# A change to a kernel

A Trainium2 kernel in raw Bass. Each change is traced through the code before it is run; then its result is given, and at the end why.

## The inputs

From the reference program:

~~~python
kernel_name = 'mk_adj_resnorm_d4_adj_r2_4a8c3d'
~~~

The reference program's inputs, by name, type and shape:

~~~text
x: float32 [1354, 64]
adj: int32 [1354, 1354]
L0_gnn_fc_w: float32 [128, 64]
L0_gnn_fc_b: float32 [64]
L0_gnn_attn_w: float32 [64, 1]
L0_gnn_attn_b: float32 [1]
L2_gnn_Qw: float32 [64, 512]
L2_gnn_Qb: float32 [512]
L2_gnn_Kw: float32 [64, 512]
L2_gnn_Kb: float32 [512]
L2_gnn_Vw: float32 [64, 512]
L2_gnn_Vb: float32 [512]
L2_gnn_a: float32 [8, 1024, 8]
L2_gnn_Pw: float32 [512, 64]
L2_gnn_Pb: float32 [64]
L3_gnn_W: float32 [64, 64]
L3_gnn_a: float32 [128, 1]
~~~

## The kernel

This version passes the check below. Parts that the changes do not touch are left out, as marked.

~~~python
from contextlib import ExitStack
import numpy as np
import concourse.bass as bass
from concourse import mybir
from concourse.alu_op_type import AluOpType as ALU
ACT = mybir.ActivationFunctionType
F32 = mybir.dt.float32
BF16 = mybir.dt.bfloat16
I32 = mybir.dt.int32
U16 = mybir.dt.uint16
X_AXIS = mybir.AxisListType.X
P = 128
N, D = 1354, 64
T = -(-N // P)
NP = T * P
LAST = N - (T - 1) * P
H = 8
DH = H * D
EPS = 1e-5
CHUNKS = [(c, min(512, N - c)) for c in range(0, N, 512)]
PADDED = [(c, min(512, NP - c)) for c in range(0, NP, 512)]
HALF = N // 2
GROUPS = [(0, 4), (4, 8), (8, T)]
W0 = 3 * D + 1
W2 = D + 1
W3 = D + 3
STAGES = 5
TA = 7
def rows_of(t):
    return LAST if t == T - 1 else P
def graph_kernel(nc, x, adj, fc_w, fc_b, attn_w, attn_b, Qw, Qb, Kw, Kb, Vw, Vb, a, Pw, Pb, W, a3, out):
    with ExitStack() as ctx:
        def sb(name, shape, dt=F32):
            return ctx.enter_context(nc.sbuf_tensor(name, shape, dt))
        def sem(name):
            return ctx.enter_context(nc.semaphore(name))
        AT = sb("AT", [P, T, NP], BF16)
        Z = sb("Z", [P, T, N])
        Zflat = Z[:, :, :].rearrange("p t n -> p (t n)")
# ... lines 40 to 46 stand in the diff
        CEN = sb("CEN", [P, T, D])
        SQ = sb("SQ", [P, T, D])
        STAT = sb("STAT", [P, 8, T])
        XT = sb("XT", [W2, NP])
        NUMT = sb("NUMT", [W2, NP])
        TERMS = sb("TERMS", [P, N], BF16)
# ... lines 53 to 57 left out
        VST = [sb(f"VST{i}", [P, T, W2]) for i in range(2)]
        B0 = sb("B0", [P, T, H])
        NEGC = sb("NEGC", [P, H])
        AB = Z[0:4 * H, T - 1, :]
        R1 = Z[0:4 * H, T - 2, :]
        MID = Z[0:4 * H, T - 3, :].bitcast(BF16)[:, 0:N]
        WH = sb("WH", [P, T, W3])
        IDF = sb("IDF", [P, P])
        IDB = sb("IDB", [P, P], BF16)
        ONES = sb("ONES", [P, P])
        QS, KS = ROW0[0][0:W2, 0:DH], ROW0[0][0:W2, DH:2 * DH]
        VS = ROW0[1][0:W2, 0:DH]
        QKT = ROW0[1][:, DH:DH + 8 * W2].rearrange("p (c d) -> p c d", d=W2)
        VWT = VST[0][0:D, 0:H, :]
# ... lines 72 to 78 stand in the diff
        WA3 = sb("WA3", [D, 2])
        FREP = sb("FREP", [D, P])
        FC1 = sb("FC1", [W2, D])
# ... lines 82 to 86 left out
        PBB = sb("PBB", [P, D])
        SC = sb("SC", [P, 3, T])
        WROW = sb("WROW", [P, T])
        MX = sb("MX", [4 * H, 4])
        MXR = sb("MXR", [4 * H, P])
        G2 = sb("G2", [P, 3, 2 * H])
# ... lines 93 to 100 stand in the diff
        PS = ctx.enter_context(nc.psum_tensor("PS", [P, 8, 512], F32))
        PSflat = PS[:, :, :].rearrange("p b n -> p (b n)")
        PSN = PSflat[:, 0:3072].rearrange("p (t n) -> p t n", n=256)
        PSTR = PSflat[:, 3072:4096].bitcast(BF16)
        ACC = PSflat[:, 0:N]
        ZP = PSflat[:, 1536:1536 + N]
        MISC = PSflat[:, 3072:4096]
        def two_banks(bank, width):
            return (PS[:, bank, 0:TA * width].rearrange("p (t n) -> p t n", n=width),
# ... lines 110 to 116 stand in the diff
        consts, x_pad, idents, an_pads = sem("consts"), sem("x_pad"), sem("idents"), sem("an_pads")
        terms_set, sel_step, lhs_set, b1_in = sem("terms_set"), sem("sel_step"), sem("lhs_set"), sem("b1_in")
        hi_ready, mid_ready, lo_ready, r1_ready = sem("hi_ready"), sem("mid_ready"), sem("lo_ready"), sem("r1_ready")
        x0t_mm, x0t_sb, wts_mm, wts_sb = sem("x0t_mm"), sem("x0t_sb"), sem("wts_mm"), sem("wts_sb")
        fold_mm, fold_sb, hid_mm = sem("fold_mm"), sem("fold_sb"), sem("hid_mm")
        score_dif, score_exp = sem("score_dif"), sem("score_exp")
        xs_ready, an_ready, at_mm, at_lo, at_hi = sem("xs_ready"), sem("an_ready"), sem("at_mm"), sem("at_lo"), sem("at_hi")
        sum0_mm, sum1_mm = sem("sum0_mm"), sem("sum1_mm")
# ... lines 125 to 136 stand in the diff
        waits_done = sem("waits_done")
        p3_ready, acc3_mm, acc3_sb, num3_mm = sem("p3_ready"), sem("acc3_mm"), sem("acc3_sb"), sem("num3_mm")
        elu_in, elu_exp, out_done = sem("elu_in"), sem("elu_exp"), sem("out_done")
        block = ctx.enter_context(nc.Block())
        @block.sync
        def _(sp):
            sp.wait_ge(x_pad, 1)
            sp.dma_start(X[0][:, 0:T - 1, :], x[0:(T - 1) * P, :].rearrange("(t p) d -> p t d", p=P)).then_inc(x_in, 16)
            sp.dma_start(X[0][0:LAST, T - 1, :], x[(T - 1) * P:N, :]).then_inc(x_in, 16)
            for t in range(T):
                if t >= STAGES:
                    sp.wait_ge(an_ready, t - STAGES + 1)
                sp.dma_start(STAGE[0:rows_of(t), t % STAGES, :], adj[t * P:t * P + rows_of(t), :]).then_inc(adj_in[t], 16)
            sp.wait_ge(lhs_set, H)
            for n, (c, w) in enumerate(CHUNKS):
# ... lines 152 to 161 stand in the diff
            def alone(ins, signal):
                count[signal.name] = count.get(signal.name, 0) + 1
                ins.then_inc(signal, 1)
                pool.wait_ge(signal, count[signal.name])
            alone(nc.gpsimd.memset(X[0][:, T - 1, :], 0.0), x_pad)
# ... lines 167 to 174 left out
            for dst, weight, bias in ((QS, Qw, Qb), (KS, Kw, Kb), (VS, Vw, Vb)):
                pool.dma_start(dst[0:D, :], weight).then_inc(w_in, 16)
                pool.dma_start(dst[D:W2, :], bias.unsqueeze(0)).then_inc(w_in, 16)
# ... lines 178 to 181 left out
                pool.dma_start(AW[:, :, k, :], a[k].rearrange("(c p) h -> p c h", p=P)).then_inc(w_in, 16)
            pool.dma_start(PBB[:, :], Pb.partition_broadcast(P)).then_inc(pb_in, 16)
# ... lines 184 to 205 stand in the diff
            act.dma_start(FC1[D:W2, :], fc_b.unsqueeze(0)).then_inc(wb_in, 16)
            act.dma_start(FC2[:, :], fc_w[D:2 * D, :]).then_inc(wb_in, 16)
# ... lines 208 to 210 left out
            nc.scalar.activation(XT[0:D, :], PSflat[0:D, 0:NP], ACT.Copy).then_inc(x0t_sb, 1)
# ... lines 212 to 226 left out
            nc.scalar.activation(AT[:, 8:T, (T - 1) * P:NP], PSTR[:, 8 * P:T * P].rearrange("p (j i) -> p j i", i=P), ACT.Copy).then_inc(at_hi, 1)
# ... lines 228 to 231 left out
            for half in range(2):
                ins = nc.scalar.activation(VWT[:, 4 * half:4 * half + 4, :], PS[0:D, half, 0:4 * W2].rearrange("p (h d) -> p h d", d=W2), ACT.Copy)
            ins.then_inc(wts_sb, 1)
            act.wait_ge(fold_mm, 1)
            nc.scalar.activation(W32[:, :], PS[0:W2, 3, 0:4 * H], ACT.Copy)
# ... lines 237 to 261 stand in the diff
                if reused:
                    act.wait_ge(p_used, (h - 1) * T + t + 1)
                act.sem_inc(waits_done, 1)
                nc.scalar.activation(Z[:, t, :], ROW0[par][:, :], ACT.Identity, bias=B0[:, t, bass.ds(h, 1)]).then_inc(z0_ready, 1)
            def exp(h, t):
                act.wait_ge(leaky_ready, h * T + t + 1)
                act.sem_inc(waits_done, 1)
                nc.scalar.activation(Z[:, t, :], Z[:, t, :], ACT.Exp, bias=NEGC[:, bass.ds(h, 1)]).then_inc(p_ready, 1)
# ... lines 270 to 273 left out
            def head(h, par, first, last):
                for t in range(T):
# ... lines 276 to 283 left out
                    elif not first:
                        exp(h - 1, T - 2 + t)
                    if t == 1 and not first:
                        val_copy(h, par)
# ... lines 288 to 298 stand in the diff
                head(2 * pair + 2, 0, False, False)
            head(H - 1, 1, False, True)
# ... lines 301 to 321 stand in the diff
            chain = sem("dve_chain")
            def link(ins):
                done[0] += 1
                ins.then_inc(chain, 1)
                dve.wait_ge(chain, done[0])
            def wide(ap, n):
                return ap.unsqueeze(2).to_broadcast([P, n, D])
            def thirds(src, dst, lo, hi):
                link(nc.vector.tensor_copy(dst[:, lo:hi, 0:D], src[:, lo:hi, :]))
# ... lines 331 to 351 stand in the diff
            dve.wait_ge(x0t_sb, 1)
            nc.vector.tensor_scalar(X1R[:, :], ONES[0:D, :], XT[0:D, 1:2], None, ALU.mult).then_inc(x1_rows, 1)
            dve.wait_ge(hid_mm, 1)
            link(nc.vector.tensor_copy(NEIGH[:, :], PS[:, 5, 0:D]))
            link(nc.vector.tensor_tensor(CEN[:, :, :], PSflat[:, 3 * 512:3 * 512 + T * D].rearrange("p (t d) -> p t d", d=D), NEIGH[:, :].unsqueeze(1).to_broadcast([P, T, D]), ALU.add))
            link(nc.vector.scalar_tensor_tensor(SQ[:, :, :], CEN[:, :, :], 0.01, CEN[:, :, :], ALU.mult, ALU.max))
            dve.wait_ge(atw_in, 32)
            link(nc.vector.tensor_tensor(CEN[:, :, :], SQ[:, :, :], ATW[:, :].unsqueeze(1).to_broadcast([P, T, D]), ALU.mult))
            link(nc.vector.tensor_reduce(SC[:, 1, :], CEN[:, :, :], X_AXIS, ALU.add))
# ... lines 361 to 367 stand in the diff
                link(nc.vector.tensor_tensor(RDEN[:, lo:hi], PSN[:, lo:hi, W0 - 1], WROW[:, lo:hi], ALU.mult))
# ... lines 369 to 418 stand in the diff
                dve.sem_inc(tiles_picked, 1)
                nc.vector.copy_predicated(Z[:, t, :], AT[:, t, 0:N].bitcast(U16), ZP).then_inc(z_ready, 1)
            def leaky(h, t):
                dve.wait_ge(z_ready, h * T + t + 1)
                nc.vector.scalar_tensor_tensor(Z[:, t, :], Z[:, t, :], 0.2, Z[:, t, :], ALU.mult, ALU.max).then_inc(leaky_ready, 1)
            def normalise_head(h, first):
                dve.wait_ge(num_mm, h + 1)
# ... lines 426 to 435 stand in the diff
                    if t > 0:
                        leaky(h, t - 1)
                    elif nth > 0:
                        leaky(h - 1, T - 1)
                    if t == 5 and nth > 0:
                        normalise_head(h - 1, nth == 1)
            head(0, 0)
            head(1, 1)
# ... lines 444 to 485 stand in the diff
            pe.wait_ge(idents, 3)
            pe.wait_ge(x_in, 32)
            for t in range(T):
                ins = tr(PSflat[0:D, t * P:(t + 1) * P], X[0][:, t, :], IDF[:, :])
            ins.then_inc(x0t_mm, 1)
            pe.wait_ge(x0t_sb, 1)
            pe.wait_ge(wb_in, 3 * 16)
            pe.wait_ge(consts, 1)
# ... lines 494 to 502 left out
            def sums(it, width, signal):
                xs = XS[0] if width == W0 else XS[1]
                for j in range(T):
                    ins = mm(PSN[:, bass.ds(it, 1), 0:width].rearrange("p a n -> p (a n)"),
                             AT[:, j, bass.ds(it * P, P)], xs[:, j, 0:width], start=j == 0, stop=j == T - 1)
                ins.then_inc(signal, 1)
# ... lines 509 to 535 left out
            for h in range(H):
                ins = mm(PS[0:W2, 6, h * D:(h + 1) * D], VWT[:, h, :], PWS[:, h, :], start=True, stop=True)
            ins.then_inc(fold_mm, 1)
            pe.wait_ge(fold_sb, 1)
            pe.wait_ge(x_ready, len(GROUPS))
# ... lines 541 to 579 stand in the diff
                             TERMS[:, c:c + w], start=True, stop=True)
                ins.then_inc(z1_mm, 1)
            def weigh(h, t, par, first):
                k = rows_of(t)
                if t == 0:
                    pe.wait_ge(val_sb, h + 1)
                pe.wait_ge(p_ready, h * T + t + 1)
                for n, (c, w) in enumerate(CHUNKS):
                    if t == 0 and not first:
                        pe.wait_ge(acc_sb, 3 * (h - 1) + n + 1)
                    ins = mm(ACC[0:W2, c:c + w], VST[par][0:k, t, :], Z[0:k, t, c:c + w], start=t == 0, stop=t == T - 1)
                    if t == T - 1:
                        ins.then_inc(acc_mm, 1)
                    if n == len(CHUNKS) - 1 and t < T - 1:
                        ins.then_inc(p_used, 1)
                if t == T - 1:
                    pe.sem_inc(p_used, 1)
            def sums_back(h):
                pe.wait_ge(acc_sb, 3 * h + 3)
                for t in range(T):
                    ins = tr(v_block(t), NUMT[:, t * P:(t + 1) * P], IDF[0:W2, 0:W2])
                ins.then_inc(num_mm, 1)
            def head(h, par, first, last):
                for t in range(T):
                    pe.wait_ge(z_ready, h * T + t + 1)
                    if t < T - 1:
# ... lines 606 to 664 stand in the diff
                for c, w in CHUNKS:
# ... lines 666 to 675 stand in the diff
    import concourse.bacc as _bacc
    from concourse.bass_utils import run_bass_kernel_spmd as _run
    nc = _bacc.Bacc("TRN2", target_bir_lowering=False, num_devices=1)
    arrays, args = {}, []
    for name in _INS:
        arr = np.ascontiguousarray(inputs[name])
        arrays[f"in_{name}_dram"] = arr
        args.append(nc.dram_tensor(f"in_{name}_dram", arr.shape, mybir.dt.from_np(arr.dtype), kind="ExternalInput").ap())
    args.append(nc.dram_tensor("out_dram", (N, D), F32, kind="ExternalOutput").ap())
# ... lines 685 to 687 left out
~~~

## The check

Each version is built for the chip and then run in the instruction-level simulator with its race detector on. The run must end, and the outputs must be finite and agree with the reference within bounds. A version can fail by a data race, a semaphore race, a deadlock, NaN or inf, wrong values, a read of memory that it has not written, or a refusal by the build. The simulator fills memory that was never written with NaN and refuses most reads of bytes that still belong to an earlier tile.

## Change 1, to the kernel above

~~~diff
--- before.py
+++ after.py
@@ -40,7 +40,8 @@
         AN_WORDS = T * NP // 2
         AN = Zflat[:, 0:AN_WORDS].bitcast(BF16).rearrange("p (t n) -> p t n", t=T)
         STAGE = Zflat[:, AN_WORDS:AN_WORDS + STAGES * N].bitcast(I32).rearrange("p (s n) -> p s n", s=STAGES)
-        X = [sb(f"X{i}", [P, T, D]) for i in range(4)]
+        X = [sb(f"X{i}", [P, T, D]) for i in range(3)]
+        X.append(X[0])
         XS = [sb(f"XS{i}", [P, T, W0], BF16) for i in range(2)]
         RES = sb("RES", [P, T, D])
         Y = sb("Y", [P, T, D])
@@ -72,7 +73,8 @@
         PWS = VST[1][0:D, 0:H, 0:D]
         AW = sb("AW", [P, 8, 2, H])
         W32 = sb("W32", [W2, 4 * H])
-        VP = sb("VP", [W2, H, W2])
+        VP = sb("VP", [W2, DH])
+        VALL = sb("VALL", [P, T, DH])
         W3S = sb("W3S", [W2, W3])
         A3 = sb("A3", [D, 2])
         WT = sb("WT", [D, D])
@@ -93,8 +95,9 @@
         RDEN = sb("RDEN", [P, T])
         NRM = sb("NRM", [P, T, D])
         MX3 = sb("MX3", [P, 3])
-        MX3T = sb("MX3T", [3, P + 1])
-        C3 = sb("C3", [P, 5])
+        MX3T = sb("MX3T", [2, P + 1])
+        NEG3 = sb("NEG3", [P, 2])
+        C3 = sb("C3", [P, 2])
         R3 = ROW0[0]
         S3 = sb("S3", [P, T])
         V3 = sb("V3", [P, T])
@@ -110,7 +113,9 @@
                     PS[:, bank + 1, 0:(T - TA) * width].rearrange("p (t n) -> p t n", n=width),
                     lambda t: PS[:, bank + t // TA, t % TA * width:t % TA * width + width])
         VA, VB, v_block = two_banks(6, W2)
-        WHA, WHB, wh_block = two_banks(3, W3)
+        def group_bank(bank, n, width):
+            tiles = GROUPS[n][1] - GROUPS[n][0]
+            return PS[:, bank + n, 0:tiles * width].rearrange("p (t n) -> p t n", n=width)
         x_in, w_in, wb_in = sem("x_in"), sem("w_in"), sem("wb_in")
         adj_in = [sem(f"adj_in{t}") for t in range(T)]
         w3_zero = sem("w3_zero")
@@ -125,12 +130,13 @@
         var_ready, rstd_ready, x_ready = sem("var_ready"), sem("rstd_ready"), sem("x_ready")
         xt_mm, xt_sb = sem("xt_mm"), sem("xt_sb")
         ab_mm, ab_sb = sem("ab_mm"), sem("ab_sb")
-        b0_mm, mxr_ready, max_mm, guards = sem("b0_mm"), sem("mxr_ready"), sem("max_mm"), sem("guards")
-        row_mm, row_sb, val_mm, val_sb = sem("row_mm"), sem("row_sb"), sem("val_mm"), sem("val_sb")
+        b0_mm, b0_sb, mxr_ready, max_mm, guards = sem("b0_mm"), sem("b0_sb"), sem("mxr_ready"), sem("max_mm"), sem("guards")
+        row_mm, row_sb, val_mm, vall_sb, val_sb = sem("row_mm"), sem("row_sb"), sem("val_mm"), sem("vall_sb"), sem("val_sb")
+        val_ones, num_read, last_mm = sem("val_ones"), sem("num_read"), sem("last_mm")
         tiles_picked = sem("tiles_picked")
         z0_ready, z1_mm, z_ready = sem("z0_ready"), sem("z1_mm"), sem("z_ready")
         leaky_ready, p_ready, p_used = sem("leaky_ready"), sem("p_ready"), sem("p_used")
-        acc_mm, acc_sb, num_mm, num_added, norm_step = sem("acc_mm"), sem("acc_sb"), sem("num_mm"), sem("num_added"), sem("norm_step")
+        acc_mm, acc_sb, num_mm, num_added, y_ready = sem("acc_mm"), sem("acc_sb"), sem("num_mm"), sem("num_added"), sem("y_ready")
         wh_mm, wh_sb, guard3 = sem("wh_mm"), sem("wh_sb"), sem("guard3")
         f_rows, f_mm, max3_ready, max3_mm = sem("f_rows"), sem("f_mm"), sem("max3_ready"), sem("max3_mm")
         v3_exp, r3_exp, pb_in, atw_in, x1_rows = sem("v3_exp"), sem("r3_exp"), sem("pb_in"), sem("atw_in"), sem("x1_rows")
@@ -152,10 +158,12 @@
                 for s, ready in enumerate((hi_ready, mid_ready, lo_ready)):
                     sp.wait_ge(ready, n + 1)
                     sp.dma_start(LHS1[96 + s:97 + s, :, c:c + w], TERMS[32 * s + 3 * H:32 * s + 4 * H, c:c + w]).then_inc(b1_in, 16)
-            sp.wait_ge(x_ready, 3 * len(GROUPS) + 1)
-            sp.dma_start(out[0:(T - 1) * P, :].rearrange("(t p) d -> p t d", p=P), Y[:, 0:T - 1, :]).then_inc(out_done, 16)
+            for n, (lo, hi) in enumerate(GROUPS):
+                whole = min(hi, T - 1)
+                sp.wait_ge(x_ready, 3 * len(GROUPS) + n + 1)
+                sp.dma_start(out[lo * P:whole * P, :].rearrange("(t p) d -> p t d", p=P), Y[:, lo:whole, :]).then_inc(out_done, 16)
             sp.dma_start(out[(T - 1) * P:N, :], Y[0:LAST, T - 1, :]).then_inc(out_done, 16)
-            sp.wait_ge(out_done, 32)
+            sp.wait_ge(out_done, (len(GROUPS) + 1) * 16)
         @block.gpsimd
         def _(pool):
             count = {}
@@ -184,22 +192,24 @@
             alone(nc.gpsimd.memset(W3S[:, :], 0.0), w3_zero)
             pool.dma_start(W3S[0:D, 0:D], W).then_inc(w_in, 16)
             alone(nc.gpsimd.memset(W3S[D:W2, D:D + 1], 1.0), consts)
-            alone(nc.gpsimd.memset(VP[:, :, D:W2], 0.0), consts)
-            alone(nc.gpsimd.memset(VP[D:W2, :, D:W2], 1.0), consts)
             alone(nc.gpsimd.memset(TERMS[96:P, :], 1.0), terms_set)
             for k in range(2):
                 alone(nc.gpsimd.tensor_tensor(SELF[:, k, :], IDF[:, k * H:(k + 1) * H], IDF[:, 32 + k * H:32 + (k + 1) * H], ALU.add), sel_step)
                 alone(nc.gpsimd.tensor_tensor(SEL[:, k, :], SELF[:, k, :], IDF[:, 64 + k * H:64 + (k + 1) * H], ALU.add), sel_step)
             alone(nc.gpsimd.tensor_copy(PICK0[:, :, :], SEL[:, 0, :].unsqueeze(2).to_broadcast([P, H, P])), terms_set)
-            for n in range(3 * len(GROUPS) + 1):
+            for n in range(4 * len(GROUPS)):
+                if n == len(GROUPS):
+                    pool.wait_ge(fold_mm, 1)
+                    for values in VST:
+                        alone(nc.gpsimd.memset(values[:, :, D:W2], 1.0), val_ones)
                 if n == 2 * len(GROUPS):
-                    for h in range(H):
-                        pool.wait_ge(norm_step, 2 * h + 2)
+                    pool.wait_ge(y_ready, 1)
+                    for h in range(H - 1):
+                        pool.wait_ge(num_read, 2 * h + 2)
                         alone(nc.gpsimd.tensor_tensor(Y[:, :, :], Y[:, :, :], NRM[:, :, :], ALU.add), num_added)
-                g = GROUPS[n % len(GROUPS)] if n < 3 * len(GROUPS) else (0, T)
+                lo, hi = GROUPS[n % len(GROUPS)]
                 pool.wait_ge(var_ready, n + 1)
-                alone(nc.gpsimd.tensor_tensor(STAT[:, 3, g[0]:g[1]], STAT[:, 2, g[0]:g[1]], STAT[:, 7, g[0]:g[1]],
-                                              ALU.pow), rstd_ready)
+                alone(nc.gpsimd.tensor_tensor(STAT[:, 3, lo:hi], STAT[:, 2, lo:hi], STAT[:, 7, lo:hi], ALU.pow), rstd_ready)
         @block.scalar
         def _(act):
             act.dma_start(FC1[0:D, :], fc_w[0:D, :]).then_inc(wb_in, 16)
@@ -237,25 +247,29 @@
             nc.scalar.activation(W3S[0:D, D + 1:D + 2], PS[0:D, 3, 65:66], ACT.Copy)
             nc.scalar.activation(W3S[0:D, D + 2:D + 3], PS[0:D, 3, 64:65], ACT.Copy)
             nc.scalar.activation(WA3[:, :], PS[0:D, 3, 64:66], ACT.Copy)
-            nc.scalar.activation(VP[:, :, 0:D], PS[0:W2, 6, :].rearrange("p (h d) -> p h d", d=D), ACT.Copy).then_inc(fold_sb, 1)
+            nc.scalar.activation(VP[:, :], PS[0:W2, 6, :], ACT.Copy).then_inc(fold_sb, 1)
             def xt_copy(layer, n):
                 lo, hi = GROUPS[n]
                 act.wait_ge(xt_mm, layer * len(GROUPS) + n + 1)
                 nc.scalar.activation(XT[0:D, lo * P:hi * P], PS[0:D, 6 + n % 2, 0:(hi - lo) * P], ACT.Copy).then_inc(xt_sb, 1)
-            for n, (c, w) in enumerate(CHUNKS):
-                xt_copy(0, n)
+            def vall_copy(lo, hi):
+                for t in range(lo, hi):
+                    act.wait_ge(val_mm, t + 1)
+                    nc.scalar.activation(VALL[:, t, :], PS[:, 1 + t % 2, :], ACT.Copy).then_inc(vall_sb, 1)
+            def ab_copy(n):
+                c, w = CHUNKS[n]
                 act.wait_ge(ab_mm, n + 1)
-                nc.scalar.activation(AB[:, c:c + w], PSflat[0:4 * H, c:c + w], ACT.Copy).then_inc(ab_sb, 1)
-            for n, (c, w) in enumerate(CHUNKS):
+                nc.scalar.activation(AB[:, c:c + w], PS[0:4 * H, 0, 0:w], ACT.Copy)
+                nc.scalar.activation(TERMS[0:32, c:c + w], PS[0:4 * H, 0, 0:w], ACT.Copy).then_inc(hi_ready, 1)
+            def mid_copy(n):
+                c, w = CHUNKS[n]
                 act.wait_ge(r1_ready, n + 1)
                 nc.scalar.activation(TERMS[32:64, c:c + w], R1[:, c:c + w], ACT.Copy).then_inc(mid_ready, 1)
             def row_copy(h, half, par):
                 act.wait_ge(row_mm, 2 * h + half + 1)
                 nc.scalar.activation(ROW0[par][:, half * HALF:(half + 1) * HALF], MISC[:, 0:HALF], ACT.Copy).then_inc(row_sb, 1)
             def val_copy(h, par):
-                act.wait_ge(val_mm, h + 1)
-                nc.scalar.activation(VST[par][:, 0:TA, :], VA, ACT.Copy)
-                nc.scalar.activation(VST[par][:, TA:T, :], VB, ACT.Copy).then_inc(val_sb, 1)
+                nc.scalar.activation(VST[par][:, :, 0:D], VALL[:, :, bass.ds(h * D, D)], ACT.Copy).then_inc(val_sb, 1)
             def z0(h, t, par, reused):
                 if t == 0:
                     act.wait_ge(row_sb, 2 * h + 2)
@@ -288,11 +302,27 @@
                     if not last:
                         if t in (7, 8):
                             row_copy(h + 1, t - 7, 1 - par)
-            val_copy(0, 0)
+            xt_copy(0, 0)
+            ab_copy(0)
+            xt_copy(0, 1)
+            ab_copy(1)
+            mid_copy(0)
+            xt_copy(0, 2)
+            ab_copy(2)
+            vall_copy(0, 2)
+            mid_copy(1)
+            vall_copy(2, 5)
+            mid_copy(2)
+            vall_copy(5, 8)
             row_copy(0, 0, 0)
             row_copy(0, 1, 0)
+            act.wait_ge(b0_sb, 1)
+            z0(0, 0, 0, False)
+            vall_copy(8, T)
+            act.wait_ge(vall_sb, T)
+            act.wait_ge(val_ones, len(VST))
+            val_copy(0, 0)
             act.wait_ge(guards, 1)
-            z0(0, 0, 0, False)
             head(0, 0, True, False)
             with act.Fori(0, H // 2 - 1) as pair:
                 head(2 * pair + 1, 1, False, False)
@@ -301,21 +331,21 @@
             exp(H - 1, T - 2)
             exp(H - 1, T - 1)
             sums_copy(H - 1)
-            for n in range(len(GROUPS)):
+            for n, (lo, hi) in enumerate(GROUPS):
                 xt_copy(1, n)
-            act.wait_ge(wh_mm, 1)
-            nc.scalar.activation(WH[:, 0:TA, :], WHA, ACT.Copy)
-            nc.scalar.activation(WH[:, TA:T, :], WHB, ACT.Copy).then_inc(wh_sb, 1)
+                act.wait_ge(wh_mm, n + 1)
+                nc.scalar.activation(WH[:, lo:hi, :], group_bank(3, n, W3), ACT.Copy).then_inc(wh_sb, 1)
             act.wait_ge(guard3, 1)
-            nc.scalar.activation(V3[:, :], WH[:, :, D + 1], ACT.Exp, bias=C3[:, 4:5]).then_inc(v3_exp, 1)
-            nc.scalar.activation(S3[:, :], WH[:, :, D + 1], ACT.Exp, bias=C3[:, 3:4], scale=-0.8)
+            nc.scalar.activation(V3[:, :], WH[:, :, D + 1], ACT.Exp, bias=C3[:, 0:1]).then_inc(v3_exp, 1)
+            nc.scalar.activation(S3[:, :], WH[:, :, D + 1], ACT.Exp, bias=C3[:, 1:2], scale=-0.8)
             act.wait_ge(f_mm, 1)
-            nc.scalar.activation(R3[:, :], ACC, ACT.Exp, bias=C3[:, 3:4], scale=0.8).then_inc(r3_exp, 1)
+            nc.scalar.activation(R3[:, :], ACC, ACT.Exp, bias=C3[:, 1:2], scale=0.8).then_inc(r3_exp, 1)
             for n, (c, w) in enumerate(CHUNKS):
                 act.wait_ge(acc3_mm, n + 1)
                 nc.scalar.activation(NUMT[:, c:c + w], ZP[0:W2, c:c + w], ACT.Copy).then_inc(acc3_sb, 1)
-            act.wait_ge(elu_in, 1)
-            nc.scalar.activation(SQ[:, :, :], CEN[:, :, :], ACT.Exp).then_inc(elu_exp, 1)
+            for n, (lo, hi) in enumerate(GROUPS):
+                act.wait_ge(elu_in, n + 1)
+                nc.scalar.activation(SQ[:, lo:hi, :], CEN[:, lo:hi, :], ACT.Exp).then_inc(elu_exp, 1)
         @block.vector
         def _(dve):
             done = [0]
@@ -331,21 +361,33 @@
                 link(nc.vector.tensor_tensor(RES[:, lo:hi, :], src[:, lo:hi, :], dst[:, lo:hi, 0:D], ALU.subtract))
                 link(nc.vector.tensor_copy(dst[:, lo:hi, D:2 * D], RES[:, lo:hi, :]))
                 return nc.vector.tensor_tensor(dst[:, lo:hi, 2 * D:3 * D], RES[:, lo:hi, :], dst[:, lo:hi, D:2 * D], ALU.subtract)
+            def tick(ins):
+                done[0] += 1
+                ins.then_inc(chain, 1)
+                return done[0]
             norms = [0]
-            def layer_norm(src, dst, lo, hi):
-                n = hi - lo
-                link(nc.vector.tensor_reduce(STAT[:, 0, lo:hi], src[:, lo:hi, :], X_AXIS, ALU.add))
-                link(nc.vector.tensor_scalar(STAT[:, 1, lo:hi], STAT[:, 0, lo:hi], 1.0 / D, None, ALU.mult))
-                link(nc.vector.tensor_tensor(CEN[:, lo:hi, :], src[:, lo:hi, :], wide(STAT[:, 1, lo:hi], n), ALU.subtract))
-                link(nc.vector.tensor_tensor(SQ[:, lo:hi, :], CEN[:, lo:hi, :], CEN[:, lo:hi, :], ALU.mult))
-                link(nc.vector.tensor_reduce(STAT[:, 4, lo:hi], SQ[:, lo:hi, :], X_AXIS, ALU.add))
-                nc.vector.tensor_scalar(STAT[:, 2, lo:hi], STAT[:, 4, lo:hi], 1.0 / D, EPS, ALU.mult, ALU.add).then_inc(var_ready, 1)
+            def var_of(src, groups, last):
+                def step(op):
+                    for g in groups:
+                        dve.wait_ge(chain, last[g])
+                        last[g] = tick(op(*g))
+                step(lambda lo, hi: nc.vector.tensor_reduce(STAT[:, 0, lo:hi], src[:, lo:hi, :], X_AXIS, ALU.add))
+                step(lambda lo, hi: nc.vector.scalar_tensor_tensor(CEN[:, lo:hi, :], wide(STAT[:, 0, lo:hi], hi - lo), -1.0 / D,
+                                                                   src[:, lo:hi, :], ALU.mult, ALU.add))
+                step(lambda lo, hi: nc.vector.tensor_tensor(SQ[:, lo:hi, :], CEN[:, lo:hi, :], CEN[:, lo:hi, :], ALU.mult))
+                step(lambda lo, hi: nc.vector.tensor_reduce(STAT[:, 4, lo:hi], SQ[:, lo:hi, :], X_AXIS, ALU.add))
+                for lo, hi in groups:
+                    dve.wait_ge(chain, last[lo, hi])
+                    nc.vector.tensor_scalar(STAT[:, 2, lo:hi], STAT[:, 4, lo:hi], 1.0 / D, EPS, ALU.mult, ALU.add).then_inc(var_ready, 1)
+            def scaled(dst, lo, hi):
                 norms[0] += 1
                 dve.wait_ge(rstd_ready, norms[0])
-                return nc.vector.tensor_tensor(dst[:, lo:hi, :], CEN[:, lo:hi, :], wide(STAT[:, 3, lo:hi], n), ALU.mult)
+                return nc.vector.tensor_tensor(dst[:, lo:hi, :], CEN[:, lo:hi, :], wide(STAT[:, 3, lo:hi], hi - lo), ALU.mult)
             def sum_thirds(dst, lo, hi):
                 link(nc.vector.tensor_reduce(dst[:, lo:hi, :], PSN[:, lo:hi, 0:3 * D].rearrange("p t (s d) -> p t d s", s=3), X_AXIS, ALU.add))
             link(nc.vector.memset(STAT[:, 7, :], -0.5))
+            nc.vector.memset(NEG3[:, 0:1], -1.0)
+            nc.vector.memset(NEG3[:, 1:2], -0.8)
             link(nc.vector.memset(NUMT[:, :], 1.0))
             dve.wait_ge(x_in, 32)
             thirds(X[0], XS[0], 0, T).then_inc(xs_ready, 1)
@@ -361,7 +403,7 @@
             link(nc.vector.tensor_scalar(SC[:, 0, :], SC[:, 1, :], ATB[:, 0:1], None, ALU.add))
             link(nc.vector.tensor_tensor(SC[:, 1, :], SC[:, 0, :], SC[:, 0, :], ALU.max))
             nc.vector.tensor_tensor(SC[:, 2, :], SC[:, 0, :], SC[:, 1, :], ALU.subtract).then_inc(score_dif, 1)
-            def layer0(lo, hi):
+            def sums0(lo, hi):
                 n = hi - lo
                 dve.wait_ge(sum0_mm, hi)
                 sum_thirds(NRM, lo, hi)
@@ -369,50 +411,61 @@
                 link(nc.vector.reciprocal(STAT[:, 5, lo:hi], RDEN[:, lo:hi]))
                 link(nc.vector.tensor_tensor(STAT[:, 6, lo:hi], STAT[:, 5, lo:hi], WROW[:, lo:hi], ALU.mult))
                 link(nc.vector.tensor_tensor(NRM[:, lo:hi, :], NRM[:, lo:hi, :], wide(STAT[:, 6, lo:hi], n), ALU.mult))
-                link(nc.vector.tensor_tensor(Y[:, lo:hi, :], NRM[:, lo:hi, :], X[0][:, lo:hi, :], ALU.add))
-                link(layer_norm(Y, X[1], lo, hi))
+                return tick(nc.vector.tensor_tensor(Y[:, lo:hi, :], NRM[:, lo:hi, :], X[0][:, lo:hi, :], ALU.add))
+            def input1(lo, hi):
+                link(scaled(X[1], lo, hi))
                 thirds(X[1], XS[1], lo, hi).then_inc(x_ready, 1)
             for t in range(T):
-                if t == 4:
-                    dve.wait_ge(score_exp, 1)
                 dve.wait_ge(at_mm, t + 1)
                 nc.vector.tensor_copy(AT[:, 0:8, t * P:(t + 1) * P], PSTR[:, 0:8 * P].rearrange("p (j i) -> p j i", i=P)).then_inc(at_lo, 1)
-                for lo, hi in GROUPS[:-1]:
-                    if t == hi:
-                        layer0(lo, hi)
-            layer0(*GROUPS[-1])
+                for g in GROUPS[:-1]:
+                    if t == g[1]:
+                        dve.wait_ge(score_exp, 1)
+                        written = sums0(*g)
+                    if t == g[1] + 1:
+                        var_of(Y, [g], {g: written})
+                    if t == g[1] + 2:
+                        input1(*g)
+            last = GROUPS[-1]
+            written = sums0(*last)
+            var_of(Y, [last], {last: written})
+            input1(*last)
+            def sums1(lo, hi):
+                dve.wait_ge(sum1_mm, hi)
+                sum_thirds(NRM, lo, hi)
+                return tick(nc.vector.scalar_tensor_tensor(Y[:, lo:hi, :], X[1][:, lo:hi, :], 2.0, NRM[:, lo:hi, :], ALU.mult, ALU.add))
             def ab_thirds(n):
                 c, w = CHUNKS[n]
-                dve.wait_ge(ab_sb, n + 1)
-                nc.vector.tensor_copy(TERMS[0:32, c:c + w], AB[:, c:c + w]).then_inc(hi_ready, 1)
                 dve.wait_ge(hi_ready, n + 1)
                 nc.vector.tensor_tensor(R1[:, c:c + w], AB[:, c:c + w], TERMS[0:32, c:c + w], ALU.subtract).then_inc(r1_ready, 1)
+                nc.vector.tensor_reduce(MX[:, n:n + 1], AB[:, c:c + w], X_AXIS, ALU.max)
                 dve.wait_ge(r1_ready, n + 1)
                 link(nc.vector.tensor_copy(MID[:, c:c + w], R1[:, c:c + w]))
                 nc.vector.tensor_tensor(TERMS[64:96, c:c + w], R1[:, c:c + w], MID[:, c:c + w], ALU.subtract).then_inc(lo_ready, 1)
-                link(nc.vector.tensor_reduce(MX[:, n:n + 1], AB[:, c:c + w], X_AXIS, ALU.max))
-            for lo, hi in GROUPS:
-                dve.wait_ge(sum1_mm, hi)
-                sum_thirds(NRM, lo, hi)
-                link(nc.vector.scalar_tensor_tensor(Y[:, lo:hi, :], X[1][:, lo:hi, :], 2.0, NRM[:, lo:hi, :], ALU.mult, ALU.add))
-                layer_norm(Y, X[2], lo, hi).then_inc(x_ready, 1)
-            for n in range(len(CHUNKS)):
+            for n, g in enumerate(GROUPS):
+                written = sums1(*g)
+                var_of(Y, [g], {g: written})
+                if n == 2:
+                    ab_thirds(0)
+                scaled(X[2], *g).then_inc(x_ready, 1)
+            for n in range(1, len(CHUNKS)):
                 ab_thirds(n)
             dve.wait_ge(at_hi, T)
+            dve.wait_ge(lo_ready, len(CHUNKS))
             link(nc.vector.tensor_reduce(MX[:, 3:4], MX[:, 0:3], X_AXIS, ALU.max))
             nc.vector.tensor_scalar(MXR[:, :], ONES[0:4 * H, :], MX[:, 3:4], None, ALU.mult).then_inc(mxr_ready, 1)
             dve.wait_ge(b0_mm, 1)
-            link(nc.vector.tensor_copy(B0[:, :, :], PS[:, 3, 64:64 + T * H].rearrange("p (t h) -> p t h", h=H)))
+            dve.wait_ge(pb_in, 16)
+            nc.vector.tensor_copy(B0[:, :, :], PS[:, 3, 0:T * H].rearrange("p (t h) -> p t h", h=H)).then_inc(b0_sb, 1)
+            nc.vector.tensor_tensor(Y[:, :, :], X[2][:, :, :], PBB[:, :].unsqueeze(1).to_broadcast([P, T, D]), ALU.add).then_inc(y_ready, 1)
             dve.wait_ge(max_mm, 1)
-            link(nc.vector.tensor_copy(G2[:, 0, :], PS[:, 4, 0:2 * H]))
-            link(nc.vector.tensor_tensor(G2[:, 1, :], PS[:, 4, 2 * H:4 * H], G2[:, 0, :], ALU.add))
+            link(nc.vector.tensor_copy(G2[:, 0, :], PS[:, 0, 0:2 * H]))
+            link(nc.vector.tensor_tensor(G2[:, 1, :], PS[:, 0, 2 * H:4 * H], G2[:, 0, :], ALU.add))
             link(nc.vector.scalar_tensor_tensor(G2[:, 2, :], G2[:, 1, :], 0.2, G2[:, 1, :], ALU.mult, ALU.max))
             link(nc.vector.tensor_tensor(G2[:, 0, 0:H], G2[:, 2, 0:H], G2[:, 2, H:2 * H], ALU.max))
             nc.vector.tensor_scalar(NEGC[:, :], G2[:, 0, 0:H], -1.0, None, ALU.mult).then_inc(guards, 1)
             dve.wait_ge(fold_sb, 1)
             nc.vector.tensor_scalar(FREP[:, :], ONES[0:D, :], WA3[:, 0:1], None, ALU.mult).then_inc(f_rows, 1)
-            dve.wait_ge(pb_in, 16)
-            link(nc.vector.tensor_tensor(Y[:, :, :], X[2][:, :, :], PBB[:, :].unsqueeze(1).to_broadcast([P, T, D]), ALU.add))
             def pick(h, t):
                 dve.wait_ge(z0_ready, h * T + t + 1)
                 dve.wait_ge(z1_mm, h * T + t + 1)
@@ -426,10 +479,10 @@
                 if not first:
                     dve.wait_ge(num_added, h)
                 nc.vector.reciprocal(RDEN[:, 0:TA], VA[:, :, D])
-                nc.vector.reciprocal(RDEN[:, TA:T], VB[:, :, D]).then_inc(norm_step, 1)
-                dve.wait_ge(norm_step, 2 * h + 1)
+                nc.vector.reciprocal(RDEN[:, TA:T], VB[:, :, D]).then_inc(num_read, 1)
+                dve.wait_ge(num_read, 2 * h + 1)
                 nc.vector.tensor_tensor(NRM[:, 0:TA, :], VA[:, :, 0:D], wide(RDEN[:, 0:TA], TA), ALU.mult)
-                nc.vector.tensor_tensor(NRM[:, TA:T, :], VB[:, :, 0:D], wide(RDEN[:, TA:T], T - TA), ALU.mult).then_inc(norm_step, 1)
+                nc.vector.tensor_tensor(NRM[:, TA:T, :], VB[:, :, 0:D], wide(RDEN[:, TA:T], T - TA), ALU.mult).then_inc(num_read, 1)
             def head(h, nth):
                 for t in range(T):
                     pick(h, t)
@@ -444,42 +497,48 @@
             with dve.Fori(2, H) as h:
                 head(h, 2)
             leaky(H - 1, T - 1)
-            normalise_head(H - 1, False)
-            dve.wait_ge(num_added, H)
+            def grouped(op, last, after=None):
+                for n, (lo, hi) in enumerate(GROUPS):
+                    if after is not None:
+                        dve.wait_ge(after, n + 1)
+                    if (lo, hi) in last:
+                        dve.wait_ge(chain, last[lo, hi])
+                    last[lo, hi] = tick(op(n, lo, hi))
+            last = {}
+            grouped(lambda n, lo, hi: nc.vector.reciprocal(RDEN[:, lo:hi], group_bank(3, n, W2)[:, :, D]), last, last_mm)
+            dve.wait_ge(num_added, H - 1)
+            grouped(lambda n, lo, hi: nc.vector.tensor_tensor(NRM[:, lo:hi, :], group_bank(3, n, W2)[:, :, 0:D], wide(RDEN[:, lo:hi], hi - lo), ALU.mult), last)
+            grouped(lambda n, lo, hi: nc.vector.tensor_tensor(Y[:, lo:hi, :], Y[:, lo:hi, :], NRM[:, lo:hi, :], ALU.add), last)
+            var_of(Y, GROUPS, last)
             for lo, hi in GROUPS:
-                layer_norm(Y, X[3], lo, hi).then_inc(x_ready, 1)
-            dve.wait_ge(wh_sb, 1)
-            for col, n_op in ((0, D + 2), (1, D + 1)):
-                nc.vector.tensor_reduce(MX3[:, col:col + 1], WH[:, 0:T - 1, n_op], X_AXIS, ALU.max)
+                scaled(X[3], lo, hi).then_inc(x_ready, 1)
+            dve.wait_ge(wh_sb, len(GROUPS))
+            nc.vector.tensor_reduce(MX3[:, 0:2], WH[:, 0:T - 1, D + 1:D + 3].rearrange("p t n -> p n t"), X_AXIS, ALU.max)
             link(nc.vector.tensor_reduce(MX3[:, 2:3], WH[:, 0:T - 1, D + 1], X_AXIS, ALU.min))
-            nc.vector.tensor_tensor(MX3[0:LAST, 0:1], MX3[0:LAST, 0:1], WH[0:LAST, T - 1, D + 2:D + 3], ALU.max)
-            nc.vector.tensor_tensor(MX3[0:LAST, 1:2], MX3[0:LAST, 1:2], WH[0:LAST, T - 1, D + 1:D + 2], ALU.max)
+            nc.vector.tensor_tensor(MX3[0:LAST, 0:2], MX3[0:LAST, 0:2], WH[0:LAST, T - 1, D + 1:D + 3], ALU.max)
             link(nc.vector.tensor_tensor(MX3[0:LAST, 2:3], MX3[0:LAST, 2:3], WH[0:LAST, T - 1, D + 1:D + 2], ALU.min))
-            nc.vector.tensor_scalar(MX3[:, 2:3], MX3[:, 2:3], -1.0, None, ALU.mult).then_inc(max3_ready, 1)
+            nc.vector.scalar_tensor_tensor(MX3[:, 1:2], MX3[:, 2:3], -1.0, MX3[:, 1:2], ALU.mult, ALU.max).then_inc(max3_ready, 1)
             dve.wait_ge(max3_mm, 1)
-            link(nc.vector.tensor_reduce(MX3T[:, P:P + 1], PS[0:3, 6, 0:P], X_AXIS, ALU.max))
-            nc.vector.tensor_scalar(MX3T[:, 0:P], ONES[0:3, :], MX3T[:, P:P + 1], None, ALU.mult).then_inc(max3_ready, 1)
+            link(nc.vector.tensor_reduce(MX3T[:, P:P + 1], PS[0:2, 6, 0:P], X_AXIS, ALU.max))
+            nc.vector.tensor_scalar(MX3T[:, 0:P], ONES[0:2, :], MX3T[:, P:P + 1], None, ALU.mult).then_inc(max3_ready, 1)
             dve.wait_ge(max3_mm, 2)
-            link(nc.vector.tensor_copy(C3[:, 0:3], PS[:, 6, 0:3]))
-            link(nc.vector.tensor_tensor(C3[:, 3:4], C3[:, 0:1], C3[:, 2:3], ALU.max))
-            nc.vector.tensor_scalar(C3[:, 4:5], C3[:, 1:2], -1.0, None, ALU.mult)
-            nc.vector.tensor_scalar(C3[:, 3:4], C3[:, 3:4], -0.8, None, ALU.mult).then_inc(guard3, 1)
+            nc.vector.tensor_tensor(C3[:, :], PS[:, 6, 0:2], NEG3[:, :], ALU.mult).then_inc(guard3, 1)
             dve.wait_ge(v3_exp, 1)
             link(nc.vector.tensor_tensor(WH[:, :, 0:W2], WH[:, :, 0:W2], V3[:, :].unsqueeze(2).to_broadcast([P, T, W2]), ALU.mult))
             dve.wait_ge(r3_exp, 1)
             for t in range(T):
                 nc.vector.scalar_tensor_tensor(Z[:, t, :], R3[:, :], S3[:, t:t + 1], AT[:, t, 0:N], ALU.max, ALU.mult).then_inc(p3_ready, 1)
-            dve.wait_ge(num3_mm, 1)
-            nc.vector.reciprocal(RDEN[:, 0:TA], VA[:, :, D])
-            link(nc.vector.reciprocal(RDEN[:, TA:T], VB[:, :, D]))
-            nc.vector.tensor_tensor(NRM[:, 0:TA, :], VA[:, :, 0:D], wide(RDEN[:, 0:TA], TA), ALU.mult)
-            link(nc.vector.tensor_tensor(NRM[:, TA:T, :], VB[:, :, 0:D], wide(RDEN[:, TA:T], T - TA), ALU.mult))
-            nc.vector.tensor_scalar(CEN[:, :, :], NRM[:, :, :], 0.0, None, ALU.min).then_inc(elu_in, 1)
-            link(nc.vector.tensor_scalar(RES[:, :, :], NRM[:, :, :], 0.0, None, ALU.max))
-            dve.wait_ge(elu_exp, 1)
-            link(nc.vector.scalar_tensor_tensor(NRM[:, :, :], SQ[:, :, :], -1.0, RES[:, :, :], ALU.add, ALU.add))
-            link(nc.vector.tensor_tensor(NRM[:, :, :], NRM[:, :, :], X[3][:, :, :], ALU.add))
-            layer_norm(NRM, Y, 0, T).then_inc(x_ready, 1)
+            last = {}
+            grouped(lambda n, lo, hi: nc.vector.reciprocal(RDEN[:, lo:hi], group_bank(0, n, W2)[:, :, D]), last, num3_mm)
+            grouped(lambda n, lo, hi: nc.vector.tensor_tensor(NRM[:, lo:hi, :], group_bank(0, n, W2)[:, :, 0:D], wide(RDEN[:, lo:hi], hi - lo), ALU.mult), last)
+            for lo, hi in GROUPS:
+                dve.wait_ge(chain, last[lo, hi])
+                nc.vector.tensor_scalar(CEN[:, lo:hi, :], NRM[:, lo:hi, :], 0.0, None, ALU.min).then_inc(elu_in, 1)
+            grouped(lambda n, lo, hi: nc.vector.scalar_tensor_tensor(RES[:, lo:hi, :], NRM[:, lo:hi, :], 0.0, X[3][:, lo:hi, :], ALU.max, ALU.add), last)
+            grouped(lambda n, lo, hi: nc.vector.scalar_tensor_tensor(NRM[:, lo:hi, :], SQ[:, lo:hi, :], -1.0, RES[:, lo:hi, :], ALU.add, ALU.add), last, elu_exp)
+            var_of(NRM, GROUPS, last)
+            for lo, hi in GROUPS:
+                scaled(Y, lo, hi).then_inc(x_ready, 1)
         @block.tensor
         def _(pe):
             mm, tr = nc.tensor.matmul, nc.tensor.transpose
@@ -541,39 +600,49 @@
             with pe.Fori(0, 2) as group:
                 for u in range(4):
                     sums(4 * group + u, 3 * D, sum1_mm)
-            for t in range(8, T):
-                sums(t, 3 * D, sum1_mm)
-            def x_transposed(layer, src, after):
-                for n, (lo, hi) in enumerate(GROUPS):
-                    pe.wait_ge(x_ready, len(GROUPS) * (layer + 1) + n + 1)
-                    if n == 2:
-                        pe.wait_ge(xt_sb, len(GROUPS) * layer + 1)
-                    for t in range(lo, hi):
-                        ins = tr(PS[0:D, 6 + n % 2, (t - lo) * P:(t - lo + 1) * P], src[:, t, :], IDF[:, :])
-                    ins.then_inc(xt_mm, 1)
-                    pe.wait_ge(xt_sb, len(GROUPS) * layer + n + 1)
-                    after(n, *CHUNKS[n])
+            def x_transposed(layer, src, n):
+                lo, hi = GROUPS[n]
+                pe.wait_ge(x_ready, len(GROUPS) * (layer + 1) + n + 1)
+                if n == 2:
+                    pe.wait_ge(xt_sb, len(GROUPS) * layer + 1)
+                for t in range(lo, hi):
+                    ins = tr(PS[0:D, 6 + n % 2, (t - lo) * P:(t - lo + 1) * P], src[:, t, :], IDF[:, :])
+                ins.then_inc(xt_mm, 1)
+            def ab(n):
+                c, w = CHUNKS[n]
+                pe.wait_ge(xt_sb, n + 1)
+                if n > 0:
+                    pe.wait_ge(hi_ready, n)
+                mm(PS[0:4 * H, 0, 0:w], W32[:, :], XT[:, c:c + w], start=True, stop=True).then_inc(ab_mm, 1)
+            def b0(lo, hi):
+                for t in range(lo, hi):
+                    ins = mm(PS[:, 3, t * H:(t + 1) * H], XT[:, t * P:(t + 1) * P], W32[:, 2 * H:3 * H], start=True, stop=True)
+                return ins
+            def values(lo, hi):
+                for t in range(lo, hi):
+                    if t >= 2:
+                        pe.wait_ge(vall_sb, t - 1)
+                    mm(PS[:, 1 + t % 2, :], XT[:, t * P:(t + 1) * P], VP[:, :], start=True, stop=True).then_inc(val_mm, 1)
             def row(h, half):
                 for c in range(0, HALF, 512):
                     w = min(512, HALF - c)
                     ins = mm(MISC[:, c:c + w], PICK0[:, bass.ds(h, 1), :].rearrange("p a n -> p (a n)"),
                              TERMS[:, half * HALF + c:half * HALF + c + w], start=True, stop=True)
                 ins.then_inc(row_mm, 1)
-            def values(h, lo, hi):
-                for t in range(lo, hi):
-                    ins = mm(v_block(t), XT[:, t * P:(t + 1) * P], VP[:, bass.ds(h, 1), :].rearrange("p a n -> p (a n)"), start=True, stop=True)
-                if hi == T:
-                    ins.then_inc(val_mm, 1)
-            pe.wait_ge(consts, 5)
-            pe.wait_ge(terms_set, 2)
-            pe.wait_ge(lhs_set, H)
-            x_transposed(0, X[2], lambda n, c, w: mm(PSflat[0:4 * H, c:c + w], W32[:, :], XT[:, c:c + w], start=True, stop=True).then_inc(ab_mm, 1))
-            for t in range(T):
-                ins = mm(PS[:, 3, 64 + t * H:64 + (t + 1) * H], XT[:, t * P:(t + 1) * P], W32[:, 2 * H:3 * H], start=True, stop=True)
-            ins.then_inc(b0_mm, 1)
-            values(0, 0, T)
+            sums(8, 3 * D, sum1_mm)
+            x_transposed(0, X[2], 0)
+            sums(9, 3 * D, sum1_mm)
+            ab(0)
+            sums(10, 3 * D, sum1_mm)
+            x_transposed(0, X[2], 1)
+            ab(1)
+            b0(0, 8)
+            x_transposed(0, X[2], 2)
+            ab(2)
+            b0(8, T).then_inc(b0_mm, 1)
+            values(0, 6)
             pe.wait_ge(mxr_ready, 1)
-            mm(PS[:, 4, 0:4 * H], MXR[:, :], IDF[0:4 * H, 0:4 * H], start=True, stop=True).then_inc(max_mm, 1)
+            mm(PS[:, 0, 0:4 * H], MXR[:, :], IDF[0:4 * H, 0:4 * H], start=True, stop=True).then_inc(max_mm, 1)
             def z1(h, t):
                 for c, w in CHUNKS:
                     ins = mm(ZP[:, c:c + w], LHS1[:, bass.ds(h, 1), t * P:(t + 1) * P].rearrange("p a n -> p (a n)"),
@@ -606,59 +675,68 @@
                         z1(h, t + 1)
                     elif not last:
                         z1(h + 1, 0)
-                    if t >= 3:
+                    if last and t >= 7:
+                        if t == 7:
+                            weigh(h, 4, par, first)
+                        weigh(h, t - 2, par, first)
+                    elif t >= 3:
                         weigh(h, t - 3, par, first)
                     elif not first:
                         weigh(h - 1, T - 3 + t, 1 - par, False)
                     if t == 4 and not first:
-                        pe.wait_ge(val_sb, h + 1)
                         sums_back(h - 1)
                     if not last:
                         if t == 6:
                             if not first:
-                                pe.wait_ge(norm_step, 2 * h)
+                                pe.wait_ge(num_read, 2 * h)
                             row(h + 1, 0)
                         if t == 7:
                             pe.wait_ge(row_sb, 2 * (h + 1) + 1)
                             row(h + 1, 1)
                         if t == 8:
                             pe.wait_ge(row_sb, 2 * (h + 1) + 2)
-                        if t >= 8:
-                            values(h + 1, 4 * (t - 8), min(4 * (t - 7), T))
             pe.wait_ge(mid_ready, len(CHUNKS))
             pe.wait_ge(lo_ready, len(CHUNKS))
-            pe.wait_ge(val_sb, 1)
             row(0, 0)
             pe.wait_ge(row_sb, 1)
             row(0, 1)
-            pe.wait_ge(guards, 1)
+            pe.wait_ge(row_sb, 2)
+            pe.wait_ge(b0_sb, 1)
             pe.wait_ge(b1_in, 3 * len(CHUNKS) * 16)
             z1(0, 0)
+            values(6, T)
+            pe.wait_ge(guards, 1)
             head(0, 0, True, False)
             with pe.Fori(0, H // 2 - 1) as pair:
                 head(2 * pair + 1, 1, False, False)
                 head(2 * pair + 2, 0, False, False)
             head(H - 1, 1, False, True)
-            for t in range(T - 3, T):
-                weigh(H - 1, t, 1, False)
-            sums_back(H - 1)
-            def group3(n, c, w):
-                for t in range(*GROUPS[n]):
-                    ins = mm(wh_block(t), XT[:, t * P:(t + 1) * P], W3S[:, :], start=True, stop=True)
-                if n == len(GROUPS) - 1:
-                    ins.then_inc(wh_mm, 1)
-                ins = mm(ACC[:, c:c + w], FREP[:, :], XT[0:D, c:c + w], start=True, stop=True)
-                if n == len(GROUPS) - 1:
-                    ins.then_inc(f_mm, 1)
-            pe.wait_ge(acc_sb, 3 * H)
-            pe.wait_ge(norm_step, 2 * H)
+            weigh(H - 1, T - 2, 1, False)
+            weigh(H - 1, T - 1, 1, False)
+            def groups_back(bank, copied, signal):
+                for n, (lo, hi) in enumerate(GROUPS):
+                    pe.wait_ge(acc_sb if signal is last_mm else acc3_sb, copied + n + 1)
+                    for t in range(lo, hi):
+                        ins = tr(PS[:, bank + n, (t - lo) * W2:(t - lo + 1) * W2], NUMT[:, t * P:(t + 1) * P], IDF[0:W2, 0:W2])
+                    ins.then_inc(signal, 1)
+            groups_back(3, 3 * (H - 1), last_mm)
+            pe.wait_ge(num_read, 2 * (H - 1))
+            for n, (lo, hi) in enumerate(GROUPS):
+                x_transposed(1, X[3], n)
+                pe.wait_ge(xt_sb, len(GROUPS) + n + 1)
+                for t in range(lo, hi):
+                    ins = mm(PS[:, 3 + n, (t - lo) * W3:(t - lo + 1) * W3], XT[:, t * P:(t + 1) * P], W3S[:, :], start=True, stop=True)
+                ins.then_inc(wh_mm, 1)
             pe.wait_ge(f_rows, 1)
-            x_transposed(1, X[3], group3)
-            pe.wait_ge(wh_sb, 1)
+            for c, w in CHUNKS[:-1]:
+                mm(ACC[:, c:c + w], FREP[:, :], XT[0:D, c:c + w], start=True, stop=True)
+            pe.wait_ge(wh_sb, len(GROUPS))
             pe.wait_ge(max3_ready, 1)
-            tr(PS[0:3, 6, 0:P], MX3[:, :], IDF[:, :]).then_inc(max3_mm, 1)
+            tr(PS[0:2, 6, 0:P], MX3[:, 0:2], IDF[:, :]).then_inc(max3_mm, 1)
+            c, w = CHUNKS[-1]
+            mm(ACC[:, c:c + w], FREP[:, :], XT[0:D, c:c + w], start=True, stop=True).then_inc(f_mm, 1)
             pe.wait_ge(max3_ready, 2)
-            mm(PS[:, 6, 0:3], MX3T[:, 0:P], IDF[0:3, 0:3], start=True, stop=True).then_inc(max3_mm, 1)
+            mm(PS[:, 6, 0:2], MX3T[:, 0:P], IDF[0:2, 0:2], start=True, stop=True).then_inc(max3_mm, 1)
             for t in range(T):
                 k = rows_of(t)
                 pe.wait_ge(p3_ready, t + 1)
@@ -666,10 +744,8 @@
                     ins = mm(ZP[0:W2, c:c + w], WH[0:k, t, 0:W2], Z[0:k, t, c:c + w], start=t == 0, stop=t == T - 1)
                     if t == T - 1:
                         ins.then_inc(acc3_mm, 1)
-            pe.wait_ge(acc3_sb, len(CHUNKS))
-            for t in range(T):
-                ins = tr(v_block(t), NUMT[:, t * P:(t + 1) * P], IDF[0:W2, 0:W2])
-            ins.then_inc(num3_mm, 1)
+            pe.wait_ge(r3_exp, 1)
+            groups_back(0, 0, num3_mm)
 _INS = ['x', 'adj', 'L0_gnn_fc_w', 'L0_gnn_fc_b', 'L0_gnn_attn_w', 'L0_gnn_attn_b', 'L2_gnn_Qw', 'L2_gnn_Qb',
         'L2_gnn_Kw', 'L2_gnn_Kb', 'L2_gnn_Vw', 'L2_gnn_Vb', 'L2_gnn_a', 'L2_gnn_Pw', 'L2_gnn_Pb', 'L3_gnn_W', 'L3_gnn_a']
 def kernel(**inputs):
~~~

### Trace

1. Hunks, in order.
- Buffers: `X` has 3 tensors with `X[3]` = `X[0]`; `VP` becomes [W2, 512]; `VALL` [P, 11, 512] F32 is new; `MX3T` and `C3` shrink; `NEG3` is new.
- `group_bank(bank, n, width)` replaces the `WHA`/`WHB` views.
- Semaphores: `b0_sb`, `vall_sb`, `val_ones`, `num_read`, `last_mm`, `y_ready` are added; `norm_step` goes.
- sync: the output leaves in three groups plus the last tile, waiting on `x_ready` 10, 11, 12.
- Pool: the `VP` memsets go, `VST` ones columns arrive behind `fold_mm`, there are 12 pow steps, and 7 additions to `Y` behind `num_read`.
- Activation: `vall_copy`, `ab_copy`, `mid_copy`; a new interleaved order before `head(0, ...)`; grouped copies for layer 3.
- Vector: `var_of`/`scaled` replace `layer_norm`; work is interleaved with the AT copies; `grouped` handles the tail.
- Tensor: the layer-1 sums mix with transposes, `ab`, `b0`; `values` runs once per tile into banks 1 and 2; the tail is regrouped.

2. Space. `VALL` adds 11*512*4 = 22528 bytes per partition. One X removes 2816 and `VP` removes 32. Net growth is near 19.7 KB. Large known tensors include `AT` 30976, `Z` 59576, `VALL` 22528, `XT` and `NUMT` 11264 together. The declarations of `ROW0`, `LHS1`, `PICK0` and several others are left out, so the total cannot be formed. About 208 KiB is usable according to the Trainium skill's SBUF page. This stays an open risk, not a finding.

3. `X[3]` as `X[0]`. The last listed reads of `X[0]` are the layer-0 `x0t` transposes, `thirds(X[0], XS[0], ...)`, and `sums0`, which adds `X[0][:, lo:hi, :]`. The new writes are `scaled(X[3], lo, hi)` after head 7, on the same Vector engine as `sums0` and behind that engine's own waits on `chain`, which cover the `thirds` and `sums0` reads, and the Tensor reads are far behind through `x0t_mm`, `x0t_sb`. The alias is harmless.

4. Ones columns in `VST`. `VWT` is `VST[0][0:D, 0:H, :]`, so column D is overwritten by `memset(values[:, :, D:W2], 1.0)`. Do the fold matmuls still read it? Pool does `pool.wait_ge(fold_mm, 1)` first, and `fold_mm` sits on the last fold matmul; the tensor page says matmuls complete in order. Activation waits `val_ones` 2 before `val_copy(0, 0)`, and Tensor reads `VST` only after `val_sb`. Is there a cycle at n = 3? Tensor signals `fold_mm` before its `pe.wait_ge(x_ready, len(GROUPS))`, and Pool's n = 0, 1, 2 are already done. Closed.

5. The waits `consts` 5, `terms_set` 2 and `lhs_set` H leave Tensor. `PICK0` is made in `alone(...)`, which Pool waits on before any pow; `rstd_ready` leads Vector to `x_ready`, on which Tensor waits. The W3S ones row precedes it on the same path. `LHS1` is behind `lhs_set` on sync and then `b1_in`. Closed.

6. Layer-1 PSUM. `PSN` puts tile t in bank t//2.
- `ab(0)` writes bank 0 after `x_transposed(0, X[2], 0)` waits `x_ready` 4, which follows `sums1(0, 4)` reading banks 0 and 1.
- `b0(0, 8)` writes bank 3 after `x_ready` 5, which follows the read of tiles 4 to 7 (banks 2, 3). It needs XT columns to 1024: `ab(1)` waited `xt_sb` 2.
- `sums(9)` and `sums(10)` write banks 4 and 5 while Vector reads banks 0 and 1.
- `values(0, 6)` writes banks 1 and 2, both free after `x_ready` 5; tile 2 waits `vall_sb` 1.
- `ab(1)` waits `hi_ready` 1, signalled by the second of the two Activation reads of bank 0; that queue is strict FIFO.
No collision appears.

7. Activation before head 0, with `val_mm` as the count. The sequence ends:
`vall_copy(0, 2)`, `mid_copy(1)`, `vall_copy(2, 5)`, `mid_copy(2)`, `vall_copy(5, 8)`, `row_copy(0, 0, 0)`, `row_copy(0, 1, 0)`, ...
`vall_copy(lo, hi)` does `act.wait_ge(val_mm, t + 1)` for each t. So the trips need: t=0: 1; t=2: 3; t=4: 5; t=5: 6; t=6: 7; t=7: 8.

8. Tensor's side. `values(0, 6)` issues t = 0 to 5, each with `.then_inc(val_mm, 1)`, bringing `val_mm` to 6. Its slot waits need `vall_sb` up to 4 (t=5 waits `vall_sb` 4), and Activation supplies those: 2 in the first call, then tiles 2, 3, 4 once `mid_copy(1)` passes. `mid_copy(1)` needs `r1_ready` 2, from Vector's `ab_thirds(1)`, which needs only `hi_ready` 2. So far all moves.
Then Tensor waits `mxr_ready` 1 (Vector: `hi_ready` 3, `lo_ready` 3, `at_hi`; all arrive without `mid_ready`) and issues the maximum matmul.
After the function definitions it runs:
`pe.wait_ge(mid_ready, len(CHUNKS))`, `pe.wait_ge(lo_ready, ...)`, `row(0, 0)`, `pe.wait_ge(row_sb, 1)`, `row(0, 1)`, `pe.wait_ge(row_sb, 2)`, `pe.wait_ge(b0_sb, 1)`, `pe.wait_ge(b1_in, ...)`, `z1(0, 0)`, and only then `values(6, T)`.

9. Can both advance? Activation passes `mid_copy(2)`, so `mid_ready` is 3 and Tensor issues `row(0, 0)`, raising `row_mm` to 1. Activation in `vall_copy(5, 8)` copies tile 5 (`val_mm` 6 is met) and stops at t = 6: `act.wait_ge(val_mm, 7)`. Tensor stops at `pe.wait_ge(row_sb, 1)`. `row_sb` is incremented only in `row_copy`, whose first call on Activation stands after `vall_copy(5, 8)`. The seventh `val_mm` comes only from `values(6, T)`, behind `row_sb` 2. Each stream is in order, and a wait blocks it.

10. Could another increment break it? `values` has two callers, (0, 6) and (6, T); the former per-head calls in Tensor's `head` were removed by the diff. `row_copy` in Activation's `head` runs later still. No left-out range lies between the listed calls in either stream, since both are inside printed hunks and the function bodies between them are printed. The wait is for ever, on every schedule.

11. The rest, briefly. Pool's seven additions wait `num_read` 2h+2, which matches two increments per head; the last head uses `last_mm`. `x_ready` totals 12, matching sync's waits. `mm(ACC ...)` for the last chunk, after `wh_sb` 3, carries `f_mm`; layer-3 `wh` banks 3 to 5 follow Vector's last read through `x_ready`. No earlier race was found, and none of this is reached.

12. Weighing: the circular wait between Activation (`val_mm` 7) and Tensor (`row_sb` 1) is certain and comes before head 0. The only thing that could come sooner is a refusal for SBUF space, whose total cannot be formed here. The forecast is a deadlock.

Verdict before the run: it deadlocks (chance of passing: 3 in 100).

### Result

The version deadlocked.

~~~text
DeadlockException: Deadlock detected!
simulate(): machine quiescent with 14 timeline(s) still parked — deadlock:
  Core 0: ACT waits for PE, PE waits for ACT.
  The program has branches, so an instruction said to be still to come may never run.
  Core 0: ACT is stuck at I-327 (Activation, kernel.py:258): val_mm (Sem157) is 6 and must be >= 7. PE I-2459 (Matmult, kernel.py:625) would add 1, but comes 6 instructions after I-2450, where PE is stuck; 4 more instructions would add to it.
  Core 0: PE is stuck at I-2450 (Matmult, kernel.py:629): row_sb (Sem156) is 0 and must be >= 1. ACT I-331 (Activation, kernel.py:270) would add 1, but comes 2 instructions after I-327, where ACT is stuck; 7 more instructions would add to i
~~~

## Trying a fix

Step 9 found this fault: ACT at `val_mm` 6, needing 7, is `vall_copy(5, 8)` at tile 6; PE at `row_sb` 0, needing 1, stands before `row(0, 1)`. The message is cut inside ACT's last clause. Tensor must issue tiles 6 and 7 before the rows, matching Activation's split at 8.

~~~diff
--- before.py
+++ after.py
@@ -641,5 +641,5 @@
             ab(2)
             b0(8, T).then_inc(b0_mm, 1)
-            values(0, 6)
+            values(0, 8)
             pe.wait_ge(mxr_ready, 1)
             mm(PS[:, 0, 0:4 * H], MXR[:, :], IDF[0:4 * H, 0:4 * H], start=True, stop=True).then_inc(max_mm, 1)
@@ -705,5 +705,5 @@
             pe.wait_ge(b1_in, 3 * len(CHUNKS) * 16)
             z1(0, 0)
-            values(6, T)
+            values(8, T)
             pe.wait_ge(guards, 1)
             head(0, 0, True, False)
~~~

Tiles 6 and 7 wait for `vall_sb` 5 and 6, which Activation reaches after `mid_copy(2)`; that needs only `r1_ready` 3 from Vector. Then `val_mm` is 8 before the rows, and tiles 8 to 10 pair with `vall_copy(8, T)`. Each tile is still issued once, the banks keep their `vall_sb` guards, and no storage is added. The main risk is a second fault in the heads or the regrouped tail, which the deadlock kept from running. Chance of passing: 87 in 100.

The patched version passed the check.

The run confirms that the deadlock is gone; the patched version was not run on a chip. The patch cures the fault; it issues tiles 6 and 7 ahead of the maximum matmul, the rows and `z1(0, 0)`, and leaves tiles 8 to 10 behind them. Corrections: the unfinished clause is on PE's line, not "ACT's". "Tensor must issue": Activation's order is another place. "after `mid_copy(2)`" fits `vall_sb` 6; `vall_copy(2, 5)` already gives 5.

## Why change 1 failed

The deciding rule is that a stream does not pass an unmet wait; it shows in the message. Before the change, `values(0, 0, T)` issued every tile of head 0 ahead of the rows, and `val_copy(0, 0)` stood ahead of the row copies, so both streams kept one order. The Trainium skill's hang page names an unsatisfiable set of semaphore waits as a hang cause, so a chip would hang too; not run there.

The trace in hindsight. The forecast was right. Step 9 decided it, on the counts of steps 7 and 8. One detail of step 6 is false, though its finding stands: `sums(9)` and `sums(10)` come behind Tensor's wait for `x_ready` 4, so Vector has already read banks 0 and 1 by then and can be reading banks 2 and 3; `sums1(8, 11)` waits `sum1_mm` 11, so banks 4 and 5 are still not read during those writes. Step 2 left the SBUF total open because declarations are left out; the result settles that doubt, since the build got as far as simulation, and the patched version has the same buffers. The trace named no second fault. The accesses of steps 3, 4 and 11 that come after the deadlock were not reached in the failing run; the patched version contains them and the check raised no objection.

To carry over. When a change splits a producer loop around other work, as `values(0, 6)` and `values(6, T)` are split here, and that work waits for a signal of the consumer's stream, check that no consumer copy ahead of that signal waits for a count beyond the first part.
